# A change to a kernel

A Trainium2 kernel in raw Bass. Each change is traced through the code before it is run; then its result is given, and at the end why.

## The inputs

The reference program's inputs, by name, type and shape:

~~~text
x: float32 [4, 1024, 256]
ctx_768: float32 [4, 77, 192]
L0_xattn_Wq: float32 [256, 512]
L0_xattn_Wk: float32 [192, 512]
L0_xattn_Wv: float32 [192, 512]
L0_xattn_Wo: float32 [512, 256]
L0_xattn_bo: float32 [256]
L0_ffn_gate_w: float32 [256, 8]
L0_ffn_w1: float32 [8, 256, 1024]
L0_ffn_b1: float32 [8, 1024]
L0_ffn_w2: float32 [8, 1024, 256]
L0_ffn_b2: float32 [8, 256]
L1_xattn_Wq: float32 [256, 1024]
L1_xattn_Wk: float32 [192, 1024]
L1_xattn_Wv: float32 [192, 1024]
L1_xattn_Wo: float32 [1024, 256]
L1_xattn_bo: float32 [256]
L1_ffn_Wg: float32 [256, 16]
L1_ffn_bg: float32 [16]
L1_ffn_w1: float32 [16, 256, 256]
L1_ffn_b1: float32 [16, 1]
L1_ffn_w2: float32 [16, 256, 256]
L1_ffn_b2: float32 [16, 1]
L1_ffn_w3: float32 [16, 256, 256]
L1_ffn_b3: float32 [16, 1]
~~~

## The kernel

This version passes the check below. Parts that the changes do not touch are left out, as marked.

~~~python
from contextlib import ExitStack
import concourse.bass as bass
from concourse import mybir
F32 = mybir.dt.float32
F32R = mybir.dt.float32r
U32 = mybir.dt.uint32
ALU = mybir.AluOpType
ACT = mybir.ActivationFunctionType
AX_X = mybir.AxisListType.X
P = 128
B, S, D = 4, 1024, 256
KD = D // P
NT = S // P
NC, DC = 77, 192
CH = DC // 2
DH = 64
GH = 8
GP = GH // 2
GW = GH * NC
HALF = GW // 2
NCH = -(-GW // P)
PW = NCH * P
E0, F0, TOPK0 = 8, 1024, 2
FT = F0 // P
CHK = 512
NCK = S // CHK
TPC = CHK // P
# ... lines 28 to 30 left out
class Program:
    def __init__(self, nc, ctx):
        self.nc, self.ctx = nc, ctx
        self.bank = [ctx.enter_context(nc.psum_tensor(f"bank{i}", [P, 512], F32)) for i in range(8)]
        self.x = self.sb("x_res", [P, B * NT, D])
        self.mean = self.sb("mean", [P, B * NT])
        self.rstd = self.sb("rstd", [P, B * NT])
        self.ident = self.sb("ident", [P, P])
        self.route_w = self.sb("route_w", [P, B, TOPK0])
        self.route_i = self.sb("route_i", [P, B, 8], U32)
        self.ffn_bias = self.sb("ffn_bias", [P, B, D])
# ... lines 42 to 44 left out
    def wait_apart(self, engine, sem, value):
        engine.wait_ge(sem, value)
        spare = self.carry[:, self.carries:self.carries + 1]
        if engine is self.nc.vector:
            engine.memset(spare, 0.0)
        else:
            engine.tensor_tensor(spare, self.one[:], self.one[:], ALU.mult)
        self.carries += 1
    def sb(self, name, shape, dt=F32):
        return self.ctx.enter_context(self.nc.sbuf_tensor(name, shape, dt))
    def sem(self, name):
        return self.ctx.enter_context(self.nc.semaphore(name))
def load_phase(pr, x_in, ident_in):
    nc = pr.nc
    with ExitStack() as ctx:
        stats = ctx.enter_context(nc.sbuf_tensor("ld_stats", [P, B, NT, 6], F32))
        mv = ctx.enter_context(nc.sbuf_tensor("ld_mv", [P, B, NT, 2], F32))
        ve = ctx.enter_context(nc.sbuf_tensor("ld_ve", [P, B, NT], F32))
        power = ctx.enter_context(nc.sbuf_tensor("ld_power", [P, NT], F32))
        batch_in = [pr.sem(f"ld_batch_in{b}") for b in range(B)]
        ident_ready = pr.sem("ld_ident_in")
        stats_done = pr.sem("ld_stats_done")
        mv_done = pr.sem("ld_mv_done")
        ve_done = pr.sem("ld_ve_done")
        power_set = pr.sem("ld_power_set")
# ... lines 70 to 103 left out
def attention_phase(pr, name, heads, ctxT_in, wqT_in, wk_in, wv_in, wo_in, bo_in):
# ... lines 105 to 108 left out
    UB = 2 * NT
    PREPS = NT * (2 // groups)
    AHEAD = 2
    LAG_T, LAG_AV, LAG_RES, LAG_ST, LAG_AG, LAG_FIN = 2, 3, 4, 6, 8, 9
    STEPS = UB + LAG_FIN + 1
    n = name
    def place(it, k):
        shift, kk = divmod(k, UB)
# ... lines 117 to 122 left out
    with ExitStack() as ctx:
        def sb(nm, shape, dt=F32):
            return ctx.enter_context(nc.sbuf_tensor(f"{n}.{nm}", shape, dt))
        def sem(nm):
            return pr.sem(f"{n}_{nm}")
# ... lines 128 to 138 left out
        xT_hi = sb("xT_hi", [P, KD, S], F32R)
        xT_lo = sb("xT_lo", [P, KD, S], F32R)
        ER = 4
# ... lines 142 to 149 left out
        stats = sb("stats", [P, NT, 6])
        mv = sb("mv", [P, 2, NT, 2])
        ve = sb("ve", [P, 2, NT])
        power = sb("power", [P, NT])
# ... lines 154 to 158 left out
        zeroed, power_set = sem("zeroed"), sem("power_set")
        misc_written, misc_hi, misc_free = sem("misc_written"), sem("misc_hi"), sem("misc_free")
        vdiag_ready = sem("vdiag_ready")
        xn_ready, bo_added = sem("xn_ready"), sem("bo_added")
# ... lines 163 to 166 left out
        ve_done = sem("ve_done")
# ... lines 168 to 170 left out
        CPB = 4
# ... lines 172 to 192 left out
        def bodies_of(engine, body):
            body(0, first=True, last=bodies == 1)
            if bodies > 3:
                with engine.Fori(1, bodies - 1) as it:
                    body(it, first=False, last=False)
            elif bodies == 3:
                body(1, first=False, last=False)
            if bodies > 1:
                body(bodies - 1, first=False, last=True)
# ... lines 202 to 224 left out
        def _(pe):
            pe.wait_ge(proj_in, 48)
            for j in range(2 * pairs):
# ... lines 228 to 230 left out
                for c in range(2):
                    mm = pe.matmul(pr.bank[j % 4][:, 0:B * NC], w[:, c, :], cT[:, c, :], start=(c == 0), stop=(c == 1))
                mm.then_inc(proj_done, 1)
            pe.wait_ge(proj_copied, 2 * pairs)
            pe.wait_ge(weights_in, 48)
            def setup(it, q, j):
                b, p, g = pass_of(it, q)
                if j < 2 * KD:
                    odd, kd = divmod(j, KD)
                    lo = DH * odd
                    for pair in range(GP):
                        mm = pe.matmul(misc_bank[:, bass.ts(pair, NC)], wqT[lo:lo + DH, g * GP + pair, bass.ts(kd, P)],
                                       kb[lo:lo + DH, pair, :], start=True, stop=True)
                else:
                    c0, m = V_USES[j - 2 * KD]
                    for c in range(c0, c0 + m):
                        inside = [h for h in range(GP) if h * 2 * NC < (c + 1) * P and (h + 1) * 2 * NC > c * P]
                        for h in inside:
                            mm = pe.matmul(misc_bank[:, bass.ts(c - c0, D)], vdiag[:, h * PW + c * P:h * PW + c * P + P],
                                           wo[:, g * GP + h, :], start=(h == inside[0]), stop=(h == inside[-1]))
                return mm
            def prep(it, k):
                for kd in range(KD):
                    mm = pe.transpose(misc_bank[:, bass.ts(kd, P)], xn[:, k % 2, bass.ts(kd, P)], pr.ident[:])
                return mm
            def misc(it, at, use):
                if use[0] == "prep":
                    pe.wait_ge(xn_ready, prep_count(it, use[1]) + 1)
# ... lines 259 to 261 left out
                (prep(it, use[1]) if use[0] == "prep" else setup(it, use[1], use[2])).then_inc(misc_written, 1)
            def scores(it, k, ready):
# ... lines 264 to 267 left out
                for half in range(2):
                    i = 0
                    for kd in range(KD):
                        for xt, gm in ((xT_hi, g_hi), (xT_lo, g_hi), (xT_hi, g_lo)):
                            mm = pe.matmul(score_bank[k % 2][half][:, 0:HALF], xt[:, kd, bass.ts(t, P)],
                                           gm[:, p, kd, bass.ts(half, HALF)], start=(i == 0), stop=(i == 3 * KD - 1))
                            i += 1
                mm.then_inc(sc_done, 1)
            def probs_transpose(it, k):
# ... lines 277 to 279 left out
                for c in range(NCH):
                    bk = probT_bank[c // CPB]
                    mm = pe.transpose(bk[:, bass.ts(c % CPB, P)], ex[:, k % ER, bass.ts(c, P)], pr.ident[:])
                mm.then_inc(tr_done, 1)
            def attend(it, k):
# ... lines 285 to 289 left out
                for c in range(NCH):
                    for pt, vm in ((pT_hi, v_hi), (pT_lo, v_hi), (pT_hi, v_lo)):
                        mm = pe.matmul(av_bank[:, 0:D], pt[:, k % 2, bass.ts(c, P)], vm[:, p, c, :],
                                       start=(i == 0), stop=(i == 3 * NCH - 1))
                        i += 1
                mm.then_inc(av_done, 1)
            for at, use in enumerate(FIRST_USES):
                misc(0, at, use)
            def body(it, first, last):
                uses = numbered(it, last)
                done = len(FIRST_USES) + it * PER_BODY
                for k in range(STEPS if last else UB):
                    if k < UB:
                        for at, use in uses[k][:1]:
                            misc(it, at, use)
                        scores(it, k, done)
                        for at, use in uses[k][1:]:
                            misc(it, at, use)
                        done = done + len(uses[k])
                    if (k >= LAG_T or not first) and k < UB + LAG_T:
                        probs_transpose(it, k - LAG_T)
                    if (k >= LAG_AV or not first) and k < UB + LAG_AV:
                        attend(it, k - LAG_AV)
            bodies_of(pe, body)
        @block.scalar
        def _(act):
            for j in range(2 * pairs):
                act.wait_ge(proj_done, j + 1)
                dst = (kT if j < pairs else vT)[:, j % pairs, :]
                act.activation(dst, pr.bank[j % 4][:, 0:B * NC], ACT.Copy).then_inc(proj_copied, 1)
# ... lines 320 to 351 left out
            def body(it, first, last):
                uses = numbered(it, last)
                for k in range(UB + LAG_T if last else UB):
                    if k < UB:
                        for at, use in uses[k]:
                            misc(it, at, use)
                    if k >= LAG_T or not first:
                        probT_copy(it, k - LAG_T)
                    if k < UB:
                        exp(it, k)
            bodies_of(act, body)
        @block.vector
        def _(dve):
            dve.memset(vdiag[:], 0.0).then_inc(zeroed, 1)
            dve.memset(ex[:, :, GW:PW], 0.0).then_inc(zeroed, 1)
            dve.sem_inc(sub_done, 2)
            dve.sem_inc(tr_done, ER)
            dve.sem_inc(av_done, 2)
            dve.sem_inc(pT_copied, 1)
            dve.sem_inc(res_done, 1)
            dve.sem_inc(misc_free, 1)
# ... lines 373 to 381 left out
            def misc(it, at, use):
                if use[0] == "prep":
                    cols = bass.ts(use[1] % NT, P)
# ... lines 385 to 403 left out
            def normalise(it, k, at):
                b, _, t = place(it, k)
                dve.wait_ge(misc_written, at)
                dve.tensor_scalar(xn[:, k % 2, :], pr.x[:, b * NT + t, :], pr.mean[:, bass.ds(b * NT + t, 1)],
                                  pr.rstd[:, bass.ds(b * NT + t, 1)], ALU.subtract, ALU.mult).then_inc(xn_ready, 1)
# ... lines 409 to 426 left out
            def exp_sum(it, k):
                u = it * UB + k
                dve.wait_ge(exp_done, u + 1)
                dve.tensor_reduce(sm[:, k % 2, :], ex[:, k % ER, 0:GW].rearrange("p (h j) -> p h j", h=GH),
                                  AX_X, ALU.add).then_inc(sum_done, 1)
# ... lines 432 to 435 left out
            def residual(it, k):
                u = it * UB + k
                b, _, t = place(it, k)
                dve.wait_ge(av_done, u + 3)
                if prep_due(k):
                    dve.wait_ge(bo_added, prep_count(it, k) + 1)
                xt = pr.x[:, b * NT + t, :]
                dve.tensor_tensor(xt, xt, av_bank[:, 0:D], ALU.add).then_inc(res_done, 1)
            def finishes(k):
                return groups == 1 or k % UB >= NT
            def tile_stats(it, k):
                b, _, t = place(it, k)
                dve.bn_stats(stats[:, t, :], pr.x[:, b * NT + t, :])
# ... lines 449 to 451 left out
            def batch_mean(it, k):
                b, p, _ = place(it, k)
                dve.tensor_copy(pr.mean[:, bass.ts(b, NT)], mv[:, p, :, 0])
                dve.tensor_scalar(ve[:, p, :], mv[:, p, :, 1], EPS, None, ALU.add).then_inc(ve_done, 1)
# ... lines 456 to 462 left out
            def body(it, first, last):
                uses = numbered(it, last)
                done = len(FIRST_USES) + it * PER_BODY
                for k in range(STEPS if last else UB):
                    if (k >= LAG_ST or not first) and finishes(k - LAG_ST) and k < UB + LAG_ST:
                        if k >= UB + LAG_RES:
                            pr.wait_apart(dve, res_done, it * UB + k - LAG_ST + 2)
                        tile_stats(it, k - LAG_ST)
                    if (k >= LAG_AG or not first) and finishes(k - LAG_AG) and k < UB + LAG_AG:
                        if k >= UB + LAG_RES:
                            dve.drain()
                        tile_mean(it, k - LAG_AG)
                    if (k >= LAG_FIN or not first) and finishes(k - LAG_FIN) and (k - LAG_FIN) % NT == NT - 1:
                        if k >= UB + LAG_RES:
                            dve.drain()
                        batch_mean(it, k - LAG_FIN)
                    if prep_due(k + AHEAD + 1) and not (last and k + AHEAD + 1 >= UB):
                        normalise(it, k + AHEAD + 1, done)
                    if (k >= LAG_RES or not first) and k < UB + LAG_RES:
                        residual(it, k - LAG_RES)
                    if k < UB:
                        for at, use in uses[k][:1]:
                            misc(it, at, use)
                        score_max(it, k)
                    if (k >= 1 or not first) and k <= UB:
                        exp_sum(it, k - 1)
                    if k < UB:
                        for at, use in uses[k][1:]:
                            misc(it, at, use)
                    if (k >= 1 or not first) and k <= UB:
                        exp_rec(it, k - 1)
                    if k < UB:
                        score_sub(it, k)
                        done = done + len(uses[k])
                        if k % NT == NT - 1 and not last:
                            place_kv(it, k // NT + 2, done)
            bodies_of(dve, body)
        @block.gpsimd
        def _(pool):
            pool.memset(power[:], -0.5).then_inc(power_set, 1)
            pool.wait_ge(power_set, 1)
# ... lines 504 to 515 left out
            def add_bo(it, k):
                b, _, t = place(it, k)
                pr.wait_apart(pool, xn_ready, prep_count(it, k) + 1)
                xt = pr.x[:, b * NT + t, :]
                pool.tensor_tensor(xt, xt, bo[:], ALU.add).then_inc(bo_added, 1)
            def rstd(it, k):
                b, p, _ = place(it, k)
                count = it * (2 // groups) + (k // NT if groups == 1 else k // UB) + 1
                pr.wait_apart(pool, ve_done, count)
                pool.tensor_tensor(pr.rstd[:, bass.ts(b, NT)], ve[:, p, :], power[:], ALU.pow)
            for k in range(AHEAD):
                add_bo(0, k)
            def body(it, first, last):
                for k in range(STEPS if last else UB):
                    if (k >= 1 or not first) and k <= UB:
                        normalise_probs(it, k - 1)
                    if (k >= LAG_T or not first) and k < UB + LAG_T:
                        probT_lo(it, k - LAG_T)
                    if k < UB and prep_due(k + AHEAD) and not (last and k + AHEAD >= UB):
                        add_bo(it, k + AHEAD)
                    if (k >= LAG_FIN or not first) and (groups == 1 or (k - LAG_FIN) % UB >= NT) and (k - LAG_FIN) % NT == NT - 1:
                        rstd(it, k - LAG_FIN)
            bodies_of(pool, body)
def router_phase(pr, gate_in, b2_in, iota_in):
    nc = pr.nc
    with ExitStack() as ctx:
        def sb(nm, shape, dt=F32):
            return ctx.enter_context(nc.sbuf_tensor(f"rt.{nm}", shape, dt))
        def sem(nm):
            return pr.sem(f"rt_{nm}")
        XR = 4
# ... lines 547 to 566 left out
        xn_ready, summed = sem("xn_ready"), sem("summed")
# ... lines 568 to 580 left out
        def _(pe):
            pe.wait_ge(ones_set, 1)
            for b in range(B):
                for t in range(NT):
                    i = b * NT + t
                    pe.wait_ge(xn_ready, i + 1)
                    for kd in range(KD):
                        mm = pe.matmul(mean_bank[:, b * KD + kd:b * KD + kd + 1], xn[:, i % XR, bass.ts(kd, P)], ones[:],
                                       start=(i == 0 and kd == 0), stop=(t == NT - 1), skip_group_check=True)
                    mm.then_inc(summed, 1)
            pe.wait_ge(mean_copied, 1)
            pe.wait_ge(const_in, 48)
            for b in range(B):
                for kd in range(KD):
                    mm = pe.matmul(logit_bank[:, bass.ts(b, E0)], meanT[:, b, kd, :], gate[:, kd, :],
                                   start=(kd == 0), stop=(kd == KD - 1))
            mm.then_inc(logits_done, 1)
            pe.wait_ge(step, STEPS)
            for b in range(B):
                mm = pe.transpose(comb_bank[0:E0, bass.ts(b, P)], comb[:, b, :], pr.ident[:])
            mm.then_inc(combT_done, 1)
            pe.wait_ge(combT_copied, 1)
            for b in range(B):
                mm = pe.matmul(bias_bank[b // 2][:, bass.ts(b % 2, D)], combT[:, b, :], b2[:], start=True, stop=True)
            mm.then_inc(bias_done, 1)
        @block.vector
        def _(dve):
            dve.memset(ones[:], 1.0).then_inc(ones_set, 1)
            for i in range(B * NT):
                if i >= XR:
                    dve.wait_ge(summed, i - XR + 1)
                dve.tensor_scalar(xn[:, i % XR, :], pr.x[:, i, :], pr.mean[:, i:i + 1], pr.rstd[:, i:i + 1],
                                  ALU.subtract, ALU.mult).then_inc(xn_ready, 1)
# ... lines 614 to 626 left out
            then(dve.tensor_reduce(neg[:], lg, AX_X, ALU.max))
            then(dve.tensor_tensor(ez[:], lg, each(neg[:]), ALU.subtract))
            dve.wait_ge(exp_done, 1)
            then(dve.tensor_reduce(tot[:], ez[:], AX_X, ALU.add))
            then(dve.reciprocal(rtot[:], tot[:]))
            then(dve.tensor_tensor(probs[:], ez[:], each(rtot[:]), ALU.mult))
            for b in range(B):
                then(dve.max(top[:, b, :], probs[:, b, :]))
                then(dve.max_index(pr.route_i[:, b, :], top[:, b, :], probs[:, b, :]))
            then(dve.tensor_copy(topi[:], pr.route_i[:]))
            then(dve.tensor_tensor(pair[:], top[:, :, 0], top[:, :, 1], ALU.add))
            then(dve.reciprocal(rpair[:], pair[:]))
            dve.tensor_tensor(pr.route_w[:], top[:, :, 0:TOPK0], rpair[:].unsqueeze(2).to_broadcast([P, B, TOPK0]),
                              ALU.mult).then_inc(bias_done, 2)
            dve.wait_ge(bias_done, 2)
            for b in range(B):
                dve.tensor_scalar(hit[:, b, 0, :], iota[:], topi[:, b, 0:1], pr.route_w[:, b, 0:1], ALU.is_equal, ALU.mult)
                then(dve.tensor_scalar(hit[:, b, 1, :], iota[:], topi[:, b, 1:2], pr.route_w[:, b, 1:2],
                                       ALU.is_equal, ALU.mult))
                then(dve.tensor_tensor(comb[:, b, :], hit[:, b, 0, :], hit[:, b, 1, :], ALU.add))
            assert count[0] == STEPS, count
            dve.wait_ge(combT_done, 1)
            dve.tensor_copy(combT[:].rearrange("e b p -> e (b p)"), comb_bank[0:E0, 0:B * P]).then_inc(combT_copied, 1)
            dve.wait_ge(bias_done, 3)
            for h in range(2):
                dve.tensor_copy(pr.ffn_bias[:, 2 * h:2 * h + 2, :].rearrange("p b d -> p (b d)"), bias_bank[h][:])
        @block.scalar
        def _(act):
            act.wait_ge(step, 2)
            act.activation(ez[:], ez[:], ACT.Exp).then_inc(exp_done, 1)
        @block.gpsimd
        def _(pool):
            pass
# ... lines 660 to 670 stand in the diff
        def sem(nm):
            return pr.sem(f"f0_{nm}")
        raw = sb("raw", [P, WC])
        w_hi = sb("w_hi", [P, JOBS, WC], F32R)
        w_lo = sb("w_lo", [P, JOBS, WC], F32R)
        b1 = sb("b1", [P, JOBS, FT])
        xT_hi = sb("xT_hi", [P, KD, S], F32R)
# ... lines 678 to 695 stand in the diff
        block = ctx.enter_context(nc.Block())
        def w1_of(w, j, kd, f):
# ... lines 698 to 717 stand in the diff
                pe.wait_ge(xn_ready, b * NT + t + 1)
                pe.wait_ge(xT_lo_done, b * NT + t + 1)
                for kd in range(KD):
# ... lines 721 to 732 stand in the diff
                        mm = pe.matmul(h_bank[i % 2][:], w1_of(wt, j, kd, f), xt[:, kd, bass.ts(c, CHK)],
                                       start=(n == 0), stop=(n == 3 * KD - 1))
# ... lines 735 to 867 stand in the diff
    ER = 32
    WC = 3 * KD * D
    GT = Q * P
    with ExitStack() as outer:
        def osb(nm, shape, dt=F32):
            return outer.enter_context(nc.sbuf_tensor(f"f1.{nm}", shape, dt))
        rows = osb("rows", [P, Q, E1], U32)
        gatew = osb("gatew", [P, Q, E1])
        with ExitStack() as ctx:
            def sb(nm, shape, dt=F32):
                return ctx.enter_context(nc.sbuf_tensor(f"f1c.{nm}", shape, dt))
            def sem(nm):
                return pr.sem(f"f1c_{nm}")
            XR = 8
            xn = sb("xn", [P, XR, D])
            xT = sb("xT", [P, 2, KD, CHK])
            wg = sb("wg", [P, KD, ER])
            bg = sb("bg", [P, 1])
            lg = sb("lg", [P, S])
            ex = sb("ex", [P, S])
            vals = sb("vals", [P, K1])
            idx = sb("idx", [P, K1], U32)
            first_row = sb("first_row", [P, 1])
            nmax = sb("nmax", [P, 1])
            tot = sb("tot", [P, 1])
            rtot = sb("rtot", [P, 1])
            idxf = sb("idxf", [P, 2, K1])
            ev = sb("ev", [P, K1])
            pv = sb("pv", [P, 2, K1])
            const_in, row_set = sem("const_in"), sem("row_set")
            xn_ready, xn_sent = sem("xn_ready"), [sem(f"xn_sent{i}") for i in range(XR)]
            tr_done, xT_copied, logits_done = sem("tr_done"), sem("xT_copied"), sem("logits_done")
# ... lines 900 to 903 left out
            t_bank = [pr.bank[2], pr.bank[3]]
            i_bank, v_bank = pr.bank[4], pr.bank[5]
            NCH8 = B * NCK
            block = ctx.enter_context(nc.Block())
            @block.sync
            def _(sp):
# ... lines 910 to 914 left out
                for i in range(B * NT):
                    sp.wait_ge(xn_ready, i + 1)
# ... lines 917 to 921 left out
            def _(pe):
                pe.wait_ge(const_in, 32)
                for i in range(B * NT):
                    pe.wait_ge(xn_ready, i + 1)
                    if i >= 2:
                        pe.wait_ge(xT_copied, i - 1)
                    for kd in range(KD):
                        mm = pe.transpose(t_bank[i % 2][:, bass.ts(kd, P)], xn[:, i % XR, bass.ts(kd, P)], pr.ident[:])
                    mm.then_inc(tr_done, 1)
                    if i % TPC == TPC - 1:
                        c = i // TPC
                        b, half = c // NCK, c % NCK
                        pe.wait_ge(xT_copied, i + 1)
                        for kd in range(KD):
                            mm = pe.matmul(lg_bank[half][ER * b:ER * b + ER, :], wg[:, kd, :], xT[:, c % 2, kd, :],
                                           start=(kd == 0), stop=(kd == KD - 1))
                        mm.then_inc(logits_done, 1)
# ... lines 939 to 943 left out
            def _(act):
                for i in range(B * NT):
                    act.wait_ge(tr_done, i + 1)
                    c, t = divmod(i, TPC)
                    if t == 0 and c >= 2:
                        act.wait_ge(logits_done, c - 1)
                    act.activation(xT[:, c % 2, :, bass.ts(t, P)],
                                   t_bank[i % 2][:, 0:D].rearrange("p (k t) -> p k t", k=KD), ACT.Copy).then_inc(xT_copied, 1)
# ... lines 952 to 956 left out
            def _(dve):
                for b in range(B):
                    dve.memset(first_row[ER * b:ER * b + ER, :], float(b * S)).then_inc(row_set, 1)
                for i in range(B * NT):
# ... lines 961 to 963 left out
                    dve.tensor_scalar(xn[:, i % XR, :], pr.x[:, i, :], pr.mean[:, i:i + 1], pr.rstd[:, i:i + 1],
                                      ALU.subtract, ALU.mult).then_inc(xn_ready, 1)
# ... lines 966 to 971 left out
                for half in range(2):
                    ins = dve.tensor_scalar(lg[:, bass.ts(half, CHK)], lg_bank[half][:], bg[:, 0:1], None, ALU.add)
                then(ins)
                for r in range(K1 // 8):
                    cols = bass.ts(r, 8)
                    then(dve.max(vals[:, cols], lg[:]))
                    if r == 0:
                        dve.tensor_scalar(nmax[:], vals[:, 0:1], -1.0, None, ALU.mult).then_inc(nmax_done, 1)
                    dve.max_index(idx[:, cols], vals[:, cols], lg[:])
                    if r == 0:
                        dve.wait_ge(exp_done, 1)
                    if r < K1 // 8 - 1:
                        then(dve.match_replace(lg[:], vals[:, cols], lg[:], LOWEST))
                then(dve.tensor_copy(ex[:, 0:1], tot[:]))
                dve.wait_ge(row_set, B)
                for a in range(2):
                    ins = dve.tensor_scalar(idxf[:, a, :], idx[:], first_row[:, 0:1], None, ALU.add)
                ins.then_inc(idx_ready, 1)
                dve.sem_inc(ev_done, 1)
# ... lines 991 to 1003 left out
        with ExitStack() as ctx:
            def sb(nm, shape, dt=F32):
                return ctx.enter_context(nc.sbuf_tensor(f"f1.{nm}", shape, dt))
            def sem(nm):
                return pr.sem(f"f1_{nm}")
            raw = sb("raw", [P, 2, WC])
            w_hi = sb("w_hi", [P, 2, WC], F32R)
            w_lo = sb("w_lo", [P, 2, WC], F32R)
# ... lines 1012 to 1022 left out
            raw_in = [sem("raw_in0"), sem("raw_in1")]
# ... lines 1024 to 1028 left out
            h_done, relu_done, h_hi, h_lo = sem("h_done"), sem("relu_done"), sem("h_hi"), sem("h_lo")
            y_done, y_out_ready = sem("y_done"), sem("y_out_ready")
            added = [sem(f"added{q}") for q in range(Q)]
            t_bank = [pr.bank[0], pr.bank[1]]
            h_bank = [pr.bank[2], pr.bank[3]]
            y_bank = [pr.bank[4], pr.bank[5]]
            block = ctx.enter_context(nc.Block())
            PAIRS = E1 // 2
            def w_of(w, s, layer, kd, cols):
                base = (layer * KD + kd) * D
                return w[:, s, base + cols.start:base + cols.stop]
            @block.sync
            def _(sp):
                for n, bi in enumerate((b1_in, b2_in, b3_in)):
                    sp.dma_start(bias[:, n, :], bi.to_broadcast([P, E1])).then_inc(bias_in, 16)
                with sp.Fori(0, PAIRS) as it:
                    for s in range(2):
                        sp.wait_ge(w_lo_done, it * 2 + s + 1)
                        for n, w in enumerate((w1_in, w2_in, w3_in)):
                            sp.dma_start(raw[:, s, bass.ts(n, KD * D)].rearrange("p (c o) -> p c o", c=KD),
                                         w[bass.ds(it * 2 + s, 1)].rearrange("e (c p) o -> p (e c) o", p=P)).then_inc(raw_in[s], 16)
                for s in range(2):
                    sp.wait_ge(raw_in[s], 48 * PAIRS)
                sp.wait_ge(bias_in, 48)
            @block.gpsimd
            def _(pool):
                def fetch(it, s):
                    e = it * 2 + s
                    pr.wait_apart(pool, in_T, e + 1)
                    pool.tensor_copy(cur_in[:, s, :], rows[:, :, bass.ds(e, 1)].rearrange("p q o -> p (q o)")).then_inc(cur_set, 1)
# ... lines 1059 to 1062 left out
                def add_out(it, s):
                    e = it * 2 + s
                    pool.tensor_copy(cur_out[:, s, :], rows[:, :, bass.ds(e, 1)].rearrange("p q o -> p (q o)")).then_inc(cur_out_set, 1)
                    pr.wait_apart(pool, cur_out_set, e + 1)
                    pr.wait_apart(pool, y_out_ready, e + 3)
                    for q in range(Q):
                        pool.indirect_dma_start(y_out.rearrange("b s d -> (b s) d"),
                                                bass.IndirectOffsetOnAxis(ap=cur_out[:, s, q:q + 1], axis=0),
                                                yo[:, s, q, :], None, compute_op=ALU.add).then_inc(added[q], 16)
                    for q in range(Q):
                        pr.wait_apart(pool, added[q], e * 16 + 16)
                    pool.sem_inc(yo_free, 1)
                pool.sem_inc(in_T, 2)
                pool.sem_inc(yo_free, 2)
# ... lines 1077 to 1086 left out
            def _(pe):
                def turn(it, s):
# ... lines 1089 to 1092 left out
                    for kd in range(KD):
                        for q in range(Q):
                            mm = pe.transpose(t_bank[s][:, kd * GT + q * P:kd * GT + q * P + P],
                                              xg[:, s, q, bass.ts(kd, P)], pr.ident[:])
                    mm.then_inc(in_T, 1)
                def layer(it, s, n):
# ... lines 1099 to 1102 left out
                    else:
                        pe.wait_ge(h_lo, it * 4 + (n - 1) * 2 + s + 1)
                    for m in range(KD):
                        i = 0
                        for kd in range(KD):
                            for wt, at in ((w_hi, a_hi), (w_hi, a_lo), (w_lo, a_hi)):
                                mm = pe.matmul(h_bank[s][:, bass.ts(m, GT)],
# ... lines 1110 to 1112 left out
                    mm.then_inc(h_done, 1)
                def last(it, s):
                    e = it * 2 + s
                    pe.wait_ge(h_lo, it * 4 + 2 + s + 1)
                    pe.wait_ge(y_out_ready, e + 1)
                    for q in range(Q):
                        i = 0
                        for kd in range(KD):
                            for wt, at in ((w_hi, a_hi), (w_hi, a_lo), (w_lo, a_hi)):
                                mm = pe.matmul(y_bank[s][:, bass.ts(q, D)], at[:, s, kd, bass.ts(q, P)],
                                               w_of(wt, s, 2, kd, slice(0, D)), start=(i == 0), stop=(i == 3 * KD - 1))
                                i += 1
                    mm.then_inc(y_done, 1)
# ... lines 1126 to 1134 left out
            def _(act):
                def split_weights(it, s):
                    act.wait_ge(raw_in[s], it * 48 + 48)
                    act.wait_ge(y_done, it * 2 + s + 1)
                    act.activation(w_hi[:, s, :], raw[:, s, :], ACT.Copy).then_inc(w_hi_done, 1)
                def input_hi(it, s):
                    act.wait_ge(in_T, it * 2 + s + 3)
                    act.activation(a_hi[:, s, :, :].rearrange("p c t -> p (c t)"), t_bank[s][:], ACT.Copy).then_inc(in_hi, 1)
                def relu(it, s, n):
# ... lines 1144 to 1148 left out
                    act.activation(a_hi[:, s, :, :].rearrange("p c t -> p (c t)"), act_f[:, s, :], ACT.Copy).then_inc(h_hi, 1)
# ... lines 1150 to 1161 left out
            def _(dve):
                dve.sem_inc(w_lo_done, 2)
                dve.sem_inc(in_lo, 2)
                dve.sem_inc(y_done, 2)
                dve.sem_inc(y_out_ready, 2)
                dve.wait_ge(bias_in, 48)
                with dve.Fori(0, PAIRS) as it:
                    pr.wait_apart(dve, y_out_ready, it * 2 + 2)
                    dve.tensor_copy(bias_now[:, :, 0:3], bias[:, :, bass.ds(it * 2, 2)].rearrange("p n s -> p s n")).then_inc(bias_set, 1)
# ... lines 1171 to 1180 left out
                    for n in range(2):
                        for s in range(2):
                            dve.wait_ge(h_hi, it * 4 + n * 2 + s + 1)
                            dve.tensor_tensor(a_lo[:, s, :, :].rearrange("p c t -> p (c t)"), act_f[:, s, :],
                                              a_hi[:, s, :, :].bitcast(F32).rearrange("p c t -> p (c t)"),
                                              ALU.subtract).then_inc(h_lo, 1)
# ... lines 1187 to 1193 left out
def build(nc, x_in, ident_in, iota_in, ctxT_in, a0, gate_in, f0, a1, f1, xn_dram, y_out, upto=9):
    with ExitStack() as ctx:
        pr = Program(nc, ctx)
# ... lines 1197 to 1263 left out
~~~

## The check

Each version is built for the chip and then run in the instruction-level simulator with its race detector on. The run must end, and the outputs must be finite and agree with the reference within bounds. A version can fail by a data race, a semaphore race, a deadlock, NaN or inf, wrong values, a read of memory that it has not written, or a refusal by the build. The simulator fills memory that was never written with NaN and refuses most reads of bytes that still belong to an earlier tile.

## Change 1, to the kernel above

~~~diff
--- before.py
+++ after.py
@@ -660,11 +660,18 @@
 def ffn0_phase(pr, w1_in, b1_in, w2_in):
     nc = pr.nc
     JOBS = TOPK0
-    SP_PIECES = 8
+    PIECES = 8
     W1C = KD * F0
     WC = W1C + FT * D
-    PIECE = WC // SP_PIECES
-    HT = JOBS * NCK * FT
+    PIECE = WC // PIECES
+    JH = NCK * FT
+    HT = JOBS * JH
+    LAG, RING = 2, 4
+    LAG_RES = LAG + 1
+    SPLIT_AT = LAG + 1
+    NEXT_LN = HT - FT
+    STATS_AT = LAG_RES + 1
+    AGGR_AT = STATS_AT + NT
     with ExitStack() as ctx:
         def sb(nm, shape, dt=F32):
             return ctx.enter_context(nc.sbuf_tensor(f"f0.{nm}", shape, dt))
@@ -678,18 +685,21 @@
         xT_lo = sb("xT_lo", [P, KD, S], F32R)
         xn = sb("xn", [P, 2, D])
         hid = sb("hid", [P, 2, CHK])
-        h_hi = sb("h_hi", [P, 2, CHK], F32R)
-        h_lo = sb("h_lo", [P, 2, CHK], F32R)
+        h_hi = sb("h_hi", [P, RING, CHK], F32R)
+        h_lo = sb("h_lo", [P, RING, CHK], F32R)
         stats = sb("stats", [P, NT, 6])
         mv = sb("mv", [P, NT, 2])
         ve = sb("ve", [P, NT])
         power = sb("power", [P, NT])
-        raw_in, raw_hi, raw_free, b1_in_done = sem("raw_in"), sem("raw_hi"), sem("raw_free"), sem("b1_in")
+        w1_in_done, w2_in_done = sem("w1_in"), sem("w2_in")
+        b1_in_done = [sem(f"b1_in{j}") for j in range(JOBS)]
+        raw_hi, raw_free = sem("raw_hi"), sem("raw_free")
         xn_ready, bias_added = sem("xn_ready"), sem("bias_added")
         xT_written, xT_hi_done, xT_lo_done = sem("xT_written"), sem("xT_hi_done"), sem("xT_lo_done")
         h_done, gelu_done, h_hi_done, h_lo_done = sem("h_done"), sem("gelu_done"), sem("h_hi_done"), sem("h_lo_done")
         y_step, y_read = sem("y_step"), sem("y_read")
         stats_done, mv_done, ve_done, rstd_done = sem("stats_done"), sem("mv_done"), sem("ve_done"), sem("rstd_done")
+        GELU_CR, Y_CR, READ_CR = JH + 2, RING, 2 * TPC
         h_bank = [pr.bank[0], pr.bank[1]]
         y_bank = pr.bank[2:6]
         t_bank = [pr.bank[6], pr.bank[7]]
@@ -698,20 +708,44 @@
             return w[:, j, kd * F0 + f * P:kd * F0 + f * P + P]
         def w2_of(w, j, f):
             return w[:, j, W1C + f * D:W1C + f * D + D]
+        def y_of(i, t):
+            return y_bank[2 * (i // FT % 2) + t // 2][:, bass.ts(t % 2, D)]
+        def parts(i):
+            i = i % HT
+            return i // JH, i // FT % NCK, i % FT
+        def bodies_of(engine, body):
+            body(0, first=True, last=False)
+            with engine.Fori(1, B - 1) as b:
+                body(b, first=False, last=False)
+            body(B - 1, first=False, last=True)
+        def preps_of_step(i, last):
+            if i < TPC:
+                return [TPC + i]
+            if i >= NEXT_LN and i < NEXT_LN + TPC and not last:
+                return [NT + i - NEXT_LN]
+            return []
+        def split_of_step(i, last):
+            j, q = i // JH, i % JH - SPLIT_AT
+            if 0 <= q < PIECES and not (last and j == JOBS - 1):
+                return [(j + 1) * PIECES + q]
+            return []
         @block.sync
         def _(sp):
             with sp.Fori(0, B) as b:
                 for j in range(JOBS):
                     e = sp.value_load(pr.route_i[0:1, b, j:j + 1], min_val=0, max_val=E0 - 1)
-                    sp.wait_ge(raw_free, b * (JOBS * SP_PIECES) + j * SP_PIECES + 1)
+                    sp.wait_ge(raw_free, b * (JOBS * PIECES) + j * PIECES + 1)
                     sp.dma_start(raw[:, 0:W1C].rearrange("p (c f) -> p c f", c=KD),
-                                 w1_in[bass.ds(e, 1)].rearrange("o (c p) f -> p (o c) f", p=P)).then_inc(raw_in, 16)
+                                 w1_in[bass.ds(e, 1)].rearrange("o (c p) f -> p (o c) f", p=P)).then_inc(w1_in_done, 16)
                     sp.dma_start(raw[:, W1C:WC].rearrange("p (c d) -> p c d", c=FT),
-                                 w2_in[bass.ds(e, 1)].rearrange("o (c p) d -> p (o c) d", p=P)).then_inc(raw_in, 16)
-                    sp.wait_ge(gelu_done, b * HT + 2)
-                    sp.dma_start(b1[:, j, :], b1_in[bass.ds(e, 1)].rearrange("o p f -> p (o f)")).then_inc(b1_in_done, 16)
-            sp.wait_ge(raw_in, 32 * JOBS * B)
-            sp.wait_ge(b1_in_done, 16 * JOBS * B)
+                                 w2_in[bass.ds(e, 1)].rearrange("o (c p) d -> p (o c) d", p=P)).then_inc(w2_in_done, 16)
+                    sp.wait_ge(gelu_done, b * HT + j * JH + GELU_CR - JH)
+                    sp.dma_start(b1[:, j, :],
+                                 b1_in[bass.ds(e, 1)].rearrange("o p f -> p (o f)")).then_inc(b1_in_done[j], 16)
+            sp.wait_ge(w1_in_done, 16 * JOBS * B)
+            sp.wait_ge(w2_in_done, 16 * JOBS * B)
+            for j in range(JOBS):
+                sp.wait_ge(b1_in_done[j], 16 * B)
         @block.tensor
         def _(pe):
             def prep(b, t):
@@ -721,12 +755,12 @@
                     mm = pe.transpose(t_bank[t % 2][:, bass.ts(kd, P)], xn[:, t % 2, bass.ts(kd, P)], pr.ident[:])
                 mm.then_inc(xT_written, 1)
             def hidden(b, i):
-                j, c, f = i // (NCK * FT), i // FT % NCK, i % FT
-                if i % (NCK * FT) == 0:
-                    pe.wait_ge(raw_free, b * (JOBS * SP_PIECES) + (j + 1) * SP_PIECES + 1)
+                j, c, f = parts(i)
+                if i % JH == 0:
+                    pe.wait_ge(raw_free, b * (JOBS * PIECES) + j * PIECES + PIECES // 2 + 1)
                 if j == 0 and f == 0:
                     pe.wait_ge(xT_lo_done, b * NT + (c + 1) * TPC + 2)
-                pe.wait_ge(gelu_done, b * HT + i + 1)
+                pe.wait_ge(gelu_done, b * HT + i - 1 + GELU_CR)
                 n = 0
                 for kd in range(KD):
                     for wt, xt in ((w_hi, xT_hi), (w_hi, xT_lo), (w_lo, xT_hi)):
@@ -735,133 +769,175 @@
                         n += 1
                 mm.then_inc(h_done, 1)
             def output(b, i):
-                j, c, f = i // (NCK * FT), i // FT % NCK, i % FT
+                j, c, f = parts(i)
+                if i % JH == 0:
+                    pe.wait_ge(raw_free, b * (JOBS * PIECES) + (i // JH + 1) * PIECES + 1)
                 pe.wait_ge(h_lo_done, b * HT + i + 3)
+                if f == 0:
+                    pe.wait_ge(y_read, b * (HT // FT * TPC) + (i // FT - 1) * TPC + READ_CR)
                 for t in range(TPC):
-                    if f == 0:
-                        pe.wait_ge(y_read, b * (HT // FT * TPC) + (i // FT) * TPC + t - TPC + 1 + TPC)
                     n = 0
                     for ht, wt in ((h_hi, w_hi), (h_lo, w_hi), (h_hi, w_lo)):
-                        mm = pe.matmul(y_bank[t][:, 0:D], ht[:, i % 2, bass.ts(t, P)], w2_of(wt, j, f),
-                                       start=(f == 0 and n == 0), stop=(f == FT - 1 and n == 2))
+                        mm = pe.matmul(y_of(i, t), ht[:, i % RING, bass.ts(t, P)], w2_of(wt, j, f),
+                                       start=(f == 0 and n == 0 and t % 2 == 0), stop=(f == FT - 1 and n == 2), skip_group_check=True)
                         n += 1
                 mm.then_inc(y_step, 1)
-            with pe.Fori(0, B) as b:
-                for t in range(NT):
-                    prep(b, t)
-                for i in range(HT + 1):
+            for t in range(TPC):
+                prep(0, t)
+            def body(b, first, last):
+                for i in range(HT + LAG if last else HT):
                     if i < HT:
                         hidden(b, i)
-                    if i >= 1:
-                        output(b, i - 1)
+                        for t in preps_of_step(i, last):
+                            prep(b, t)
+                    if i >= LAG or not first:
+                        output(b, i - LAG)
+            bodies_of(pe, body)
         @block.scalar
         def _(act):
             def split_hi(b, piece):
-                j, q = divmod(piece, SP_PIECES)
+                g, q = divmod(piece, PIECES)
                 if q == 0:
-                    act.wait_ge(raw_in, b * (32 * JOBS) + 32 * (j + 1))
-                    act.wait_ge(y_step, b * HT + 2)
-                act.activation(w_hi[:, j, bass.ts(q, PIECE)], raw[:, bass.ts(q, PIECE)], ACT.Copy).then_inc(raw_hi, 1)
+                    act.wait_ge(w1_in_done, b * (16 * JOBS) + 16 * (g + 1))
+                    if g:
+                        act.wait_ge(y_step, b * HT + (g - 1) * JH + Y_CR)
+                if q == PIECES // 2:
+                    act.wait_ge(w2_in_done, b * (16 * JOBS) + 16 * (g + 1))
+                act.activation(w_hi[:, g % JOBS, bass.ts(q, PIECE)], raw[:, bass.ts(q, PIECE)],
+                               ACT.Copy).then_inc(raw_hi, 1)
             def prep(b, t):
                 act.wait_ge(xT_written, b * NT + t + 1)
-                act.activation(xT_hi[:, :, bass.ts(t, P)], t_bank[t % 2][:, 0:D].rearrange("p (c t) -> p c t", c=KD),
+                act.activation(xT_hi[:, :, bass.ts(t % NT, P)],
+                               t_bank[t % 2][:, 0:D].rearrange("p (c t) -> p c t", c=KD),
                                ACT.Copy).then_inc(xT_hi_done, 1)
             def gelu(b, i):
-                j, f = i // (NCK * FT), i % FT
+                j, f = i // JH, i % FT
+                if i % JH == 0:
+                    act.wait_ge(b1_in_done[j], b * 16 + 16)
                 act.wait_ge(h_done, b * HT + i + 1)
                 act.wait_ge(h_lo_done, b * HT + i + 1)
-                if i == 0:
-                    act.wait_ge(b1_in_done, b * (16 * JOBS) + 16 * JOBS)
                 act.activation(hid[:, i % 2, :], h_bank[i % 2][:], ACT.Gelu, bias=b1[:, j, f:f + 1]).then_inc(gelu_done, 1)
-            with act.Fori(0, B) as b:
-                for t in range(NT):
-                    prep(b, t)
-                for q in range(SP_PIECES):
-                    split_hi(b, q)
+            for t in range(TPC):
+                prep(0, t)
+            for piece in range(PIECES):
+                split_hi(0, piece)
+            def body(b, first, last):
                 for i in range(HT):
                     gelu(b, i)
-                    if i < SP_PIECES:
-                        split_hi(b, SP_PIECES + i)
+                    for t in preps_of_step(i, last):
+                        prep(b, t)
+                    for piece in split_of_step(i, last):
+                        split_hi(b, piece)
+            bodies_of(act, body)
         @block.vector
         def _(dve):
             dve.sem_inc(raw_free, 1)
             dve.sem_inc(xT_lo_done, 2)
-            dve.sem_inc(gelu_done, 2)
+            dve.sem_inc(gelu_done, GELU_CR)
             dve.sem_inc(h_lo_done, 2)
-            dve.sem_inc(y_read, TPC)
-            dve.sem_inc(y_step, 2)
+            dve.sem_inc(y_read, READ_CR)
+            dve.sem_inc(y_step, Y_CR)
             def normalise(b, t):
-                dve.wait_ge(xT_written, b * NT + t - 1) if t >= 2 else None
+                if t >= 2:
+                    dve.wait_ge(xT_written, b * NT + t - 1)
                 col = bass.ds(b * NT + t, 1)
                 dve.tensor_scalar(xn[:, t % 2, :], pr.x[:, b * NT + t, :], pr.mean[:, col], pr.rstd[:, col],
                                   ALU.subtract, ALU.mult).then_inc(xn_ready, 1)
             def prep_lo(b, t):
                 dve.wait_ge(xT_hi_done, b * NT + t + 1)
-                cols = bass.ts(t, P)
+                cols = bass.ts(t % NT, P)
                 dve.tensor_tensor(xT_lo[:, :, cols], t_bank[t % 2][:, 0:D].rearrange("p (c t) -> p c t", c=KD),
                                   xT_hi[:, :, cols].bitcast(F32), ALU.subtract).then_inc(xT_lo_done, 1)
             def split_lo(b, piece):
-                j, q = divmod(piece, SP_PIECES)
-                dve.wait_ge(raw_hi, b * (JOBS * SP_PIECES) + piece + 1)
+                g, q = divmod(piece, PIECES)
+                dve.wait_ge(raw_hi, b * (JOBS * PIECES) + piece + 1)
                 cols = bass.ts(q, PIECE)
-                dve.tensor_tensor(w_lo[:, j, cols], raw[:, cols], w_hi[:, j, cols].bitcast(F32),
+                dve.tensor_tensor(w_lo[:, g % JOBS, cols], raw[:, cols], w_hi[:, g % JOBS, cols].bitcast(F32),
                                   ALU.subtract).then_inc(raw_free, 1)
             def split_hidden(b, i):
-                dve.wait_ge(gelu_done, b * HT + i + 3)
-                dve.wait_ge(y_step, b * HT + i + 1)
-                dve.tensor_copy(h_hi[:, i % 2, :], hid[:, i % 2, :]).then_inc(h_hi_done, 1)
+                dve.wait_ge(gelu_done, b * HT + i + 1 + GELU_CR)
+                dve.wait_ge(y_step, b * HT + i - RING + 1 + Y_CR)
+                dve.tensor_copy(h_hi[:, i % RING, :], hid[:, i % 2, :]).then_inc(h_hi_done, 1)
                 dve.wait_ge(h_hi_done, b * HT + i + 1)
-                dve.tensor_tensor(h_lo[:, i % 2, :], hid[:, i % 2, :], h_hi[:, i % 2, :].bitcast(F32),
+                dve.tensor_tensor(h_lo[:, i % RING, :], hid[:, i % 2, :], h_hi[:, i % RING, :].bitcast(F32),
                                   ALU.subtract).then_inc(h_lo_done, 1)
             def residual(b, i):
-                j, c = i // (NCK * FT), i // FT % NCK
-                dve.wait_ge(y_step, b * HT + i + 3)
+                j, c, _ = parts(i)
+                shift = i // HT
+                dve.wait_ge(y_step, b * HT + i + 1 + Y_CR)
                 for t in range(TPC):
-                    xt = pr.x[:, b * NT + c * TPC + t, :]
+                    tile = c * TPC + t + shift * NT
+                    xt = pr.x[:, b * NT + tile, :]
                     if j == 0:
-                        dve.wait_ge(bias_added, b * NT + c * TPC + t + 1)
+                        dve.wait_ge(bias_added, b * NT + tile + 1)
                     elif t == 0:
-                        dve.wait_ge(y_read, b * (JOBS * NCK * TPC) + TPC * (NCK + c + 1))
-                    dve.scalar_tensor_tensor(out=xt, in0=y_bank[t][:, 0:D], scalar=pr.route_w[:, b, j:j + 1], in1=xt,
+                        dve.wait_ge(y_read, b * (HT // FT * TPC) + (i // FT + 1 - NCK) * TPC + READ_CR)
+                    dve.scalar_tensor_tensor(out=xt, in0=y_of(i, t), scalar=pr.route_w[:, b + shift, j:j + 1], in1=xt,
                                              op0=ALU.mult, op1=ALU.add).then_inc(y_read, 1)
+            def tile_stats(b, t):
+                if t == 0:
+                    pr.wait_apart(dve, y_read, (b + 1) * (HT // FT * TPC) + READ_CR)
+                dve.bn_stats(stats[:, t, :], pr.x[:, b * NT + t, :]).then_inc(stats_done, 1)
             def batch_stats(b):
-                pr.wait_apart(dve, rstd_done, b + 1)
-                pr.wait_apart(dve, y_read, (b + 1) * (JOBS * NCK * TPC) + TPC)
-                for t in range(NT):
-                    dve.bn_stats(stats[:, t, :], pr.x[:, b * NT + t, :]).then_inc(stats_done, 1)
                 pr.wait_apart(dve, stats_done, b * NT + NT)
                 for t in range(NT):
                     dve.bn_aggr(mv[:, t, :], stats[:, t, :]).then_inc(mv_done, 1)
                 pr.wait_apart(dve, mv_done, b * NT + NT)
+                pr.wait_apart(dve, rstd_done, b + 1)
                 dve.tensor_copy(pr.mean[:, bass.ts(b, NT)], mv[:, :, 0])
                 dve.tensor_scalar(ve[:], mv[:, :, 1], EPS, None, ALU.add).then_inc(ve_done, 1)
-            with dve.Fori(0, B) as b:
-                for t in range(NT):
-                    normalise(b, t)
-                    if t >= 1:
-                        prep_lo(b, t - 1)
-                prep_lo(b, NT - 1)
-                for q in range(SP_PIECES):
-                    split_lo(b, q)
-                for i in range(HT + 1):
+            normalise(0, 0)
+            for t in range(TPC):
+                normalise(0, t + 1)
+                prep_lo(0, t)
+            for piece in range(PIECES):
+                split_lo(0, piece)
+            def body(b, first, last):
+                for i in range(HT + LAG_RES + 1 if last else HT):
                     if i < HT:
                         split_hidden(b, i)
-                        if i < SP_PIECES:
-                            split_lo(b, SP_PIECES + i)
-                    if i >= 1 and i % FT == 0:
-                        residual(b, i - 1)
-                batch_stats(b)
+                        for t in preps_of_step(i, last):
+                            if t + 1 < (NT if last else NT + TPC + 1):
+                                normalise(b, t + 1)
+                            prep_lo(b, t)
+                        for piece in split_of_step(i, last):
+                            split_lo(b, piece)
+                    if (i >= LAG_RES or not first) and (i - LAG_RES) % FT == FT - 1:
+                        residual(b, i - LAG_RES)
+                    if not first and STATS_AT <= i < AGGR_AT:
+                        tile_stats(b - 1, i - STATS_AT)
+                    if not first and i == AGGR_AT:
+                        batch_stats(b - 1)
+                if last:
+                    for t in range(NT):
+                        tile_stats(b, t)
+                    batch_stats(b)
+            bodies_of(dve, body)
         @block.gpsimd
         def _(pool):
+            def add_bias(b, t):
+                shift = t // NT
+                pr.wait_apart(pool, xn_ready, b * NT + t + 1)
+                xt = pr.x[:, b * NT + t, :]
+                pool.tensor_tensor(xt, xt, pr.ffn_bias[:, b + shift, :], ALU.add).then_inc(bias_added, 1)
+            def rstd(b):
+                pr.wait_apart(pool, ve_done, b + 1)
+                pool.tensor_tensor(pr.rstd[:, bass.ts(b, NT)], ve[:], power[:], ALU.pow).then_inc(rstd_done, 1)
             pool.memset(power[:], -0.5).then_inc(rstd_done, 1)
             pool.wait_ge(rstd_done, 1)
-            with pool.Fori(0, B) as b:
-                for t in range(NT):
-                    pr.wait_apart(pool, xn_ready, b * NT + t + 1)
-                    xt = pr.x[:, b * NT + t, :]
-                    pool.tensor_tensor(xt, xt, pr.ffn_bias[:, b, :], ALU.add).then_inc(bias_added, 1)
-                pr.wait_apart(pool, ve_done, b + 1)
-                pool.tensor_tensor(pr.rstd[:, bass.ts(b, NT)], ve[:], power[:], ALU.pow).then_inc(rstd_done, 1)
+            for t in range(TPC):
+                add_bias(0, t)
+            def body(b, first, last):
+                for t in range(TPC, NT):
+                    add_bias(b, t)
+                if not first:
+                    rstd(b - 1)
+                if not last:
+                    for t in range(NT, NT + TPC):
+                        add_bias(b, t)
+                else:
+                    rstd(b)
+            bodies_of(pool, body)
 def expert_choice_phase(pr, y_out, xn_dram, wg_in, bg_in, w1_in, b1_in, w2_in, b2_in, w3_in, b3_in):
     nc = pr.nc
     Q = B // 2
~~~

### Trace

1. The diff in order.
 - Constants: `PIECES = 8`, `JH` = 16, `HT` = 32, `LAG` 2, `RING` 4, `LAG_RES` 3, `SPLIT_AT` 3, `NEXT_LN` 24, `STATS_AT` 4, `AGGR_AT` 12.
 - Buffers: `h_hi` and `h_lo` grow to 4 slots.
 - Semaphores: `raw_in` splits into `w1_in_done` and `w2_in_done`; `b1_in_done` is one per job. Credits become `GELU_CR` 18, `Y_CR` 4, `READ_CR` 8.
 - Helpers: `y_of`, `parts`, `bodies_of`, `preps_of_step`, `split_of_step`.
 - SP: new counts. PE: banks 2..5 used as two pairs, start only for even t, output two steps behind.
 - ACT: preps and splits move into the steps.
 - DVE: same, with residual three steps behind and the previous batch's statistics at steps 4..12.
 - Pool: bias additions for the next batch, `rstd` one batch late.

2. Space. The two rings add 8 KiB. The phase holds raw 16, w_hi and w_lo 64, xT 16, xn 2, hid 4, h 16 KiB, about 118; the printed residents add about 37. That is far under 208 KiB. Two semaphores are added; the total cannot be formed from the printed lines.

3. Weight loads. WC = 4096 and PIECE = 512, so W1 (2048 columns) is pieces 0..3 and W2 is 4..7. SP waits `raw_free` b*16+j*8+1, meaning all earlier pieces are subtracted. ACT waits for w1 at q=0 and w2 at q=4. With g=2 in body 0 the count is 48, the third load, which is batch 1 job 0. Each load semaphore has one DMA in flight, since the next load needs pieces that waited on the last.

4. Does a split overwrite weights in use? g=1 goes to slot 1 and waits y_step b*32+4, all outputs of the earlier batch. g=2 goes to slot 0 and waits b*32+20, outputs 0..15 of this batch. Hidden(15) precedes output(15) on PE, and the Trainium skill's TensorE page says matmuls complete in program order. Both slots are free. DVE writes `w_lo` after `raw_hi`, so it inherits that order.

5. PE's weight reads. `hidden` at i=16 waits raw_free b*16+13: the credit, job 0's eight pieces and four of job 1. `output` at 16 waits b*16+17, all eight. At i=0 in body 1 they are 21 and 25, matching g=2 pieces split in body 0. Every weight is written before use.

6. b1. SP waits 2, 18, then 34 and 50 on `gelu_done`. 34 is 18 plus 16 gelus, so b1 slot 0 is free; 50 is 18 plus 32. `gelu` waits its own job's semaphore at b*16+16. Could ACT's increments stand in for the initial credit at waits 2 or 18? The first gelu needs `h_done`, and hidden(0) waits 17, reachable only by DVE's 18. No ambiguity.

7. Hidden ring. hidden(i) waits i-1+18: gelus to i-2 are done, so h_bank[i%2] is free. gelu(i) waits h_lo_done i+1 with credit 2, so hid is free. split_hidden(i) waits y_step i+1 with credit 4: outputs to i-4 are done, matching RING 4. output(i) waits i+3, h_lo of i. In the next body output(-2) uses slot -2%4 = 2, equal to 30%4.

8. y banks. Group g uses pair g%2; i=-1 gives -1//8%2 = 1, as 31 does. PE at f=0 waits y_read b*16+(g-1)*4+8, which means groups to g-2 are read. For g=2, b=0 it is 12, the residual of group 0 at DVE step 10, while PE is at step 18. DVE reads the other pair during that time, so no bank conflict.

9. Start flag. Does t=1 add to stale data, having no start? At t=0, n=0 the start clears the written-bits of the whole 2 KiB bank, as the Trainium skill's PSUM page states. Columns 256..511 are then overwritten by t=1's first matmul and accumulated afterwards. Starting t=1 would have cleared t=0's bits; the code avoids it with `t % 2 == 0`. At f>0 nothing starts. The values hold.

10. Transposes. Order is t 0..3 before, 4..7 at steps 0..3, 8..11 at steps 24..27. Tile 8 overwrites xT columns 0..3's first tile; its last reader, hidden(23), precedes the transpose on PE, and ACT waits `xT_written`. Tiles 4..7 of the next batch follow hidden(31) likewise. Hidden(0) of body 1 waits xT_lo_done 14 = 12 + 2, tiles through 11. t_bank reuse: prep(9) in body 0 waits 10, prep_lo(7).

11. xn. DVE normalises 0..4 first, then 5..8, then 9..12. Tile 12 is the next body's tile 4, where normalise resumes at 5. The last body stops at 7. Each waits for transpose t-2. The counts run without gap, and normalise(8) at step 3 needs 7 transposes, the seventh being prep(6) at PE step 2.

12. Bias and residual. Pool adds 0..3, 4..7, then 8..11 with `ffn_bias[b+1]`, each after `xn_ready`. Residual for j=0 waits `bias_added` of its tile. For i=-1: j=1, c=1, tile t-4, route_w of b-1, and y_read wait b*16-8+8, groups 0 and 1 of the earlier batch. Residual runs at steps 10, 18, 26, next body's 2, and 34 in the last body, whose range reaches 35. None is missed or doubled.

13. Statistics. tile_stats(b-1,0) at step 4 waits y_read b*16+8, reached at step 2. batch_stats waits stats_done b*8 for its argument b-1, eight per batch. `rstd_done` is now waited after `bn_aggr`. Is mv rewritten while still read? Its readers are DVE instructions a whole body earlier, and DVE has since waited on `h_hi_done` from later instructions of its own queue; the printed FIFO order closes this. `ve` is still written after the rstd_done wait, so Pool has finished reading it.

14. Deadlock. Pool in body b: biases 4..7, rstd(b-1) waiting for DVE step 12, then 8..11, needed only by residual(b+1,7). DVE step 12 needs rstd_done b, from an earlier body. ACT split at step 3 needs a load that SP issues after `raw_free` b*16+9, already reached; at step 19 it needs raw_free b*16+17, reached at DVE step 10. SP's intervening b1 wait is for the previous batch's gelus. PE's last steps reach 33, output(31), which residual at 34 awaits. Final SP waits of 128, 128 and 64 match eight loads and four per job. No cycle.

15. `wait_apart` calls in this phase rise from 13 to 39 columns of `carry`: Pool 4+8+9+6 = 27, DVE 4+8 = 12. Its width is in left-out lines, so no verdict can rest on it.

16. Weighing. No printed line gives a fault. The riskiest access is the second half-bank accumulation without start, closed by `start=(f == 0 and n == 0 and t % 2 == 0)` with the bank-wide clear, together with the `y_read` wait at f=0. The residual risk is the unseen width of `carry` and the semaphore total. The forecast is that the version passes.

Verdict before the run: it passes the check (chance of passing: 85 in 100).

### Result

The version passed the check.

## Why change 1 passed

A near version failed with a data race:

~~~text
RaceCondition: Single-core race (core 0)
WRITE(f0.ve) without proper synchronization with prior op READ(f0.ve) which is Pool instruction #219, but this WRITE is only synchronized with Pool instructions through #217.
Prior Instruction I-7600 :  PL TensorTensor out=[dt.float32@rstd_set+16:[[32, 128], [1, 8]]] in=[dt.float32@f0.ve_set:[[8, 128], [1, 8]], dt.float32@f0.power_set:[[8, 128], [1, 8]]] op=AluOpType.pow 
[cut]
~~~

From that version to this one:

~~~diff
--- before.py
+++ after.py
@@ -699,5 +699,5 @@
         h_done, gelu_done, h_hi_done, h_lo_done = sem("h_done"), sem("gelu_done"), sem("h_hi_done"), sem("h_lo_done")
         y_step, y_read = sem("y_step"), sem("y_read")
-        stats_done, mv_done, ve_done, power_set = sem("stats_done"), sem("mv_done"), sem("ve_done"), sem("power_set")
+        stats_done, mv_done, ve_done, rstd_done = sem("stats_done"), sem("mv_done"), sem("ve_done"), sem("rstd_done")
         GELU_CR, Y_CR, READ_CR = JH + 2, RING, 2 * TPC
         h_bank = [pr.bank[0], pr.bank[1]]
@@ -780,5 +780,5 @@
                     for ht, wt in ((h_hi, w_hi), (h_lo, w_hi), (h_hi, w_lo)):
                         mm = pe.matmul(y_of(i, t), ht[:, i % RING, bass.ts(t, P)], w2_of(wt, j, f),
-                                       start=(f == 0 and n == 0), stop=(f == FT - 1 and n == 2), skip_group_check=True)
+                                       start=(f == 0 and n == 0 and t % 2 == 0), stop=(f == FT - 1 and n == 2), skip_group_check=True)
                         n += 1
                 mm.then_inc(y_step, 1)
@@ -884,4 +884,5 @@
                     dve.bn_aggr(mv[:, t, :], stats[:, t, :]).then_inc(mv_done, 1)
                 pr.wait_apart(dve, mv_done, b * NT + NT)
+                pr.wait_apart(dve, rstd_done, b + 1)
                 dve.tensor_copy(pr.mean[:, bass.ts(b, NT)], mv[:, :, 0])
                 dve.tensor_scalar(ve[:], mv[:, :, 1], EPS, None, ALU.add).then_inc(ve_done, 1)
@@ -922,7 +923,7 @@
             def rstd(b):
                 pr.wait_apart(pool, ve_done, b + 1)
-                pool.tensor_tensor(pr.rstd[:, bass.ts(b, NT)], ve[:], power[:], ALU.pow)
-            pool.memset(power[:], -0.5).then_inc(power_set, 1)
-            pool.wait_ge(power_set, 1)
+                pool.tensor_tensor(pr.rstd[:, bass.ts(b, NT)], ve[:], power[:], ALU.pow).then_inc(rstd_done, 1)
+            pool.memset(power[:], -0.5).then_inc(rstd_done, 1)
+            pool.wait_ge(rstd_done, 1)
             for t in range(TPC):
                 add_bias(0, t)
~~~

`ve` has a single slot shared by all batches: DVE writes it in `batch_stats`, and Pool reads it in `rstd(b)`. `pr.wait_apart(dve, rstd_done, b + 1)` stands before the `ve` write. The value b + 1 counts the `power` memset plus the `pow` of batches 0 to b-1, because both instructions carry `.then_inc(rstd_done, 1)`. So Pool has finished with the old `ve` before it is overwritten. For batch 3 the wait is 4, which includes `rstd(2)`.

The near version had no such wait, and its `pow` incremented nothing; only the memset had a semaphore, `power_set`. Its message names exactly that: `WRITE(f0.ve)` against the Pool `pow` that reads `f0.ve`, #219, while the write is ordered with Pool only through #217. The printed message does not show the writing instruction; the only printed `f0.ve` writer is the `tensor_scalar` in `batch_stats`. The deciding rule, that a reused buffer's reader must be waited for, comes from the message and the code.

The near version also started the odd tile of each shared y bank. By the PSUM page that clears the even tile's written-bits, so its next matmul would overwrite the f = 0 part. The message does not report this; the numeric effect is not run.

On a chip. No chip run of this version is shown, and a pass in the simulator leaves that open.

The trace in hindsight. The forecast was right. Step 13 decided it: it places the `ve` write after the `rstd_done` wait. Step 9 correctly closes the start flag.

One false phrase is in step 13: `mv` readers are "a whole body earlier". In the last body `batch_stats(2)` runs at step 12 and `batch_stats(3)` after step 34, in the same body. The `h_hi_done` waits of steps 13 to 31 still lie between them.

Steps 2 and 15 leave the semaphore total and the `carry` width to left-out lines. The pass settles both doubts for this build; the recounted 39 `wait_apart` columns hold.

To carry over. When a software-pipelining change moves one batch's statistics into a later batch's body, check that the next write of each single-slot buffer passed to another engine comes behind a wait that shows its reader complete. Where two accumulation groups open at once now share a PSUM bank and quadrant, check that none but the first one issued there starts.
